# A change to a kernel

A Trainium2 kernel in raw Bass. Each change is traced through the code before it is run; then its result is given, and at the end why.

## The inputs

From the reference program:

~~~python
kernel_name = 'mk_gnn_preln_d1_gnn_r8_7d2c9c'
~~~

The reference program's inputs, by name, type and shape:

~~~text
x: float32 [6250, 128]
src: int32 [100000]
dst: int32 [100000]
edge_type_8: int32 [100000]
node_type_8: int32 [6250]
L0_gnn_Wk: float32 [2, 8, 128, 128]
L0_gnn_Wq: float32 [2, 8, 128, 128]
L0_gnn_Wv: float32 [2, 8, 128, 128]
L0_gnn_Wa: float32 [2, 8, 128, 128]
L0_gnn_pri: float32 [2, 8, 8]
L0_gnn_Watt: float32 [2, 8, 8, 16, 16]
L0_gnn_Wmsg: float32 [2, 8, 8, 16, 16]
L0_gnn_skip: float32 [2, 8]
L0_gnn_ln_g: float32 [2, 128]
L0_gnn_ln_b: float32 [2, 128]
L0_gnn_Wff: float32 [128, 128]
L0_gnn_bff: float32 [128]
~~~

## The kernel

This version passes the check below. Parts that the changes do not touch are left out, as marked.

~~~python
import concourse.bass as bass
from concourse import mybir
from contextlib import ExitStack
F32 = mybir.dt.float32
BF16 = mybir.dt.bfloat16
I32 = mybir.dt.int32
ALU = mybir.AluOpType
ACT = mybir.ActivationFunctionType
AX = mybir.AxisListType
P = 128
N = 6250
E = 100000
D = 128
H = 8
HS = D // H
TN = 8
R = 8
L = 2
NT = 50
NP = NT * P
TT = N // P + TN
# ... lines 22 to 24 left out
B = 56
U = 4
T = B * G
EP = T * P
Q = 112
K7 = T // Q
W = K7 * P
NB = 16
# ... lines 33 to 35 left out
class Signals(dict):
    def __init__(self, sem, stage):
        self.sem, self.stage = sem, stage
    def __missing__(self, name):
        self[name] = self.sem(f"{self.stage}_{name}")
        return self[name]
    def clear(self, engine):
        for x in self.values():
            engine.sem_clear(x)
def constants(nc, sb, sem, weights):
    c = {}
# ... lines 47 to 52 stand in the diff
    c["ones"] = sb("ones", [P, P])
    c["tile_mask"] = sb("tile_mask", [GH, G])
# ... lines 55 to 69 stand in the diff
            g.affine_select(out=c["ident"][:, :], in_=one[:, :], compare_op=ALU.is_equal, fill=0.0, base=0,
                            pattern=[[1, P]], channel_multiplier=-1).then_inc(made, 1)
            g.affine_select(out=c["before"][:, :], in_=one[:, :], compare_op=ALU.is_ge, fill=0.0, base=-1,
                            pattern=[[1, P]], channel_multiplier=-1).then_inc(made, 1)
            g.affine_select(out=c["head_of_feature"][:, :], in_=one[0:H, :], compare_op=ALU.is_ge, fill=0.0,
                            base=0, pattern=[[1, D]], channel_multiplier=-HS).then_inc(made, 1)
            g.affine_select(out=c["tile_mask"][:, :], in_=one[0:GH, 0:G], compare_op=ALU.is_ge, fill=0.0,
                            base=0, pattern=[[-H, G]], channel_multiplier=1).then_inc(made, 1)
            pool.wait_ge(made, 7)
            g.affine_select(out=c["head_of_feature"][:, :], in_=c["head_of_feature"][:, :], compare_op=ALU.is_ge,
                            fill=0.0, base=HS - 1, pattern=[[-1, D]], channel_multiplier=HS).then_inc(made, 1)
            g.affine_select(out=c["tile_mask"][:, :], in_=c["tile_mask"][:, :], compare_op=ALU.is_ge,
                            fill=0.0, base=H - 1, pattern=[[H, G]], channel_multiplier=-1).then_inc(made, 1)
        @block.vector
# ... lines 84 to 95 stand in the diff
    EVEN = 96
    s = Signals(sem, "lists")
    with ExitStack() as st:
        sb = lambda n, sh, d=F32: st.enter_context(nc.sbuf_tensor(n, sh, d))
        pb = lambda n, sh: st.enter_context(nc.psum_tensor(n, sh, F32))
        dsts, srcs, rels, prev = (sb(f"l_{n}", [Q, W], I32) for n in ("dst", "src", "rel", "prev"))
        lead = sb("l_lead", [1, 1], I32)
        falls, count, one = sb("l_falls", [Q, W]), sb("l_count", [Q, 1]), sb("l_one", [Q, 1])
        type_row, type_f, kind_of = sb("l_type_row", [NT, P], I32), sb("l_type_f", [NT, P]), sb("l_kind_of", [P, NT])
        one_of = sb("l_one_of", [P, TN, NT])
# ... lines 106 to 117 left out
        with nc.Block() as block:
# ... lines 119 to 185 left out
                then(v.tensor_tensor(order["at"][:, :, :], order["run"][:, :, :], order["all"][:, :, :], ALU.subtract))
                then(v.tensor_tensor(order["at"][:, :, :], order["at"][:, :, :], per_kind(shift_), ALU.add))
                then(v.tensor_tensor(flat(order["at"]), flat(order["at"]), ps_before[:, 0:TN * NT], ALU.add))
                then(v.tensor_tensor(order["at"][:, :, :], order["at"][:, :, :], one_of[:, :, :], ALU.mult))
# ... lines 190 to 201 left out
                then(v.tensor_scalar(hi_of[:, :], c["row"][:, 0:NT], float(NOWHERE), None, ALU.subtract))
# ... lines 203 to 210 left out
                then(v.tensor_copy(tile_n[:, :], c["row"][:, 0:TT]))
# ... lines 212 to 216 left out
                then(v.tensor_tensor(tab["type"][:, :, :], kind[:, :].rearrange("p (t o) -> p t o", o=1).to_broadcast([P, TT, TN]),
                                     c["type_iota"][:, :].rearrange("p (o k) -> p o k", o=1).to_broadcast([P, TT, TN]), ALU.is_equal))
# ... lines 219 to 221 left out
                then(v.tensor_copy(tab["id"][:, :], id_f[:, :]))
# ... lines 223 to 225 left out
            def _(pe):
# ... lines 227 to 234 left out
                for i in range(NT):
                    ins = t.matmul(ps_id[:, 0:2 * TT], tab["at_place"][:, i, :], numbers[:, i, :, :].rearrange("p a t -> p (a t)"),
# ... lines 237 to 241 left out
            @block.scalar
            def _(act):
                act.wait_ge(s["filled"], 7 + 2 * L)
                with nc.allow_non_contiguous_dma(reason="small weights, once"):
                    for l in range(L):
                        for i, name in enumerate(("Watt", "Wmsg")):
                            for hd in range(H):
                                at = hd % 2 * HS
                                nc.scalar.dma_start(c["bd"][l][i][hd * HS:(hd + 1) * HS, :, at:at + HS],
                                                    weights[name][l, hd].rearrange("r i o -> i r o")).then_inc(c["relations_in"], 16)
# ... lines 252 to 257 stand in the diff
def edge_sort(nc, c, sem, edge_dst, edge_key, unsorted, slots):
    s = Signals(sem, "sort")
    C1, C2 = 10, 6
    with ExitStack() as st:
        sb = lambda n, sh, d=F32: st.enter_context(nc.sbuf_tensor(f"s_{n}", sh, d))
        dst, key = sb("dst", [P, T], I32), sb("key", [P, T], I32)
        dstf, number = sb("dstf", [P, T]), sb("number", [P, T])
        after, diag, same = sb("after", [P, P]), sb("diag", [P, P]), sb("same", [P, P])
        zero, count, run = sb("zero", [P, NT]), sb("count", [P, NT]), sb("run", [P, NT])
        col, rank, total, held, place = (sb(n, [P, 1]) for n in ("col", "rank", "total", "held", "place"))
        idx, key_c, to, to1 = (sb(n, [P, 1], I32) for n in ("idx", "key_c", "to", "to1"))
# ... lines 269 to 276 left out
        with nc.Block() as block:
# ... lines 278 to 346 left out
                    nc.tensor.matmul(ps1[:, :], c["before"][:, :], run[:, NT - 1:NT], start=True, stop=True).then_inc(s["pe"], 1)
            @block.gpsimd
            def _(pool):
                g = nc.gpsimd
                at = lambda ap: bass.IndirectOffsetOnAxis(ap=ap[:, 0:1], axis=0)
# ... lines 352 to 381 left out
def edge_tables(nc, c, sem, x, edge_dst, edge_key, tab, scratch):
    s = Signals(sem, "tables")
    with ExitStack() as st:
        sb = lambda n, sh, d=F32: st.enter_context(nc.sbuf_tensor(n, sh, d))
        cur, prev, key, lo_i, hi_i = (sb(f"e_{n}", [Q, W], I32) for n in ("cur", "prev", "key", "lo_i", "hi_i"))
        start, cid, rank, keyf, lo, hi = (sb(f"e_{n}", [Q, W]) for n in ("start", "cid", "rank", "keyf", "lo", "hi"))
        base, w0 = sb("e_base", [Q, 1]), sb("e_w0", [Q, K7])
# ... lines 389 to 400 left out
        slot, slot_i = sb("e_slot", [P, NT]), sb("e_slot_i", [P, NT], I32)
# ... lines 402 to 404 left out
        ps_t = [st.enter_context(nc.psum_tensor(f"e_ps_t{u}", [P, K7 + 1, P], F32)) for u in range(2)]
        ps_h = st.enter_context(nc.psum_tensor("e_ps_h", [P, NT], F32))
        ps_s = st.enter_context(nc.psum_tensor("e_ps_s", [P, 256], F32))
        ps_slot = st.enter_context(nc.psum_tensor("e_ps_slot", [P, 512], F32))
        LOADS = 2
        TL = TT // LOADS
# ... lines 411 to 413 left out
        with nc.Block() as block:
# ... lines 415 to 474 left out
                then(v.tensor_copy(row_of[:, :, :], c["row"][:, :].rearrange("p (r o) -> p r o", o=1).to_broadcast([P, P, G])))
# ... lines 476 to 525 left out
                did(v.tensor_copy(tab["slot"][:, :], slot_f[:, :]))
                dve.wait_ge(s["rows_in"], 48)
                then(v.tensor_scalar(tab["through"][:, :], tab["pass"][:, :], 0.0, None, ALU.is_equal))
                did(v.tensor_scalar(tab["apart"][:, :], tab["through"][:, :], -1.0, 1.0, ALU.mult, ALU.add))
            @block.tensor
            def _(pe):
# ... lines 532 to 534 left out
                for i, a in enumerate((keyf, lo, hi)):
                    pe.wait_ge(s["dv"], (7, 7, 14)[i])
                    for k in range(K7):
                        last = t.transpose(ps_t[i % 2][:, k, 0:Q], a[:, k * P:(k + 1) * P], c["ident"][0:Q, 0:Q])
# ... lines 539 to 541 left out
                def count(b, u):
                    pe.wait_ge(s["hot"], b * 2 + 2)
                    for g in range(G):
                        last = t.matmul(ps_h[:, :], hot_lo[u][:, :, g], hot_hi[u][:, :, g], start=False, stop=False)
# ... lines 546 to 554 left out
                for i in range(NT):
                    last = t.matmul(ps_slot[:, 0:2 * TT], tab["at_place"][:, i, :], slots[:, i, :, :].rearrange("p a t -> p (a t)"),
# ... lines 557 to 559 left out
            def _(pool):
                g = nc.gpsimd
                g.memset(zero_b[:, :], 0.0).then_inc(s["filled"], 1)
                g.iota(n_i[:, :], [[P, NT]], base=0, channel_multiplier=1).then_inc(s["filled"], 1)
                g.memset(zero_rank[:, :], 0.0).then_inc(s["pads"], 1)
                g.memset(tab["key"][:, T:T + U * G], 0).then_inc(s["pads"], 1)
                for i in range(TT):
                    g.indirect_dma_start(out=tab["x"][:, i, :], out_offset=None, in_=x[:, :], in_offset=bass.IndirectOffsetOnAxis(ap=tab["id"][:, i:i + 1], axis=0),
                                         bounds_check=N - 1, oob_is_err=False).then_inc(x_in[i // TL], 16)
                for n in range(LOADS):
                    pool.wait_ge(x_in[n], 16 * TL)
def node_stage(nc, c, s, own, spent, l, tab, scratch, acc, weights, out):
    first, last = l == 0, l == L
# ... lines 573 to 579 stand in the diff
    def count(signals, at, times):
        turns = len(signals)
        before = l if signals is not ag_in else l - 1
        return 16 * (before * len(range(at % turns, TT, turns)) + times)
    rows_in = [s[f"rows_in{n}"] for n in range(LOADS)]
    h_out = [s[f"h_out{u}"] for u in range(NQ)]
    a_out = [s[f"a_out{u}"] for u in range(4)]
    with ExitStack() as st:
        sb = lambda n, sh, d=F32: st.enter_context(nc.sbuf_tensor(f"n{l}_{n}", sh, d))
        pb = lambda n, sh: st.enter_context(nc.psum_tensor(f"n{l}_{n}", sh, F32))
        wide = pb("wide", [P, 4, 512])
# ... lines 591 to 593 left out
        norm = [sb(f"norm{u}", [P, D]) for u in range(NQ)]
        ht = [sb(f"ht{u}", [P, P]) for u in range(2)]
        if first:
            off = sb("off", [P, TT])
# ... lines 598 to 613 stand in the diff
            q_sb = [sb(f"q_sb{u}", [P, D]) for u in range(NQ)]
            kv = [sb(f"kv{u}", [P, R, 2, D]) for u in range(KV)]
        else:
            wff, bff = sb("wff", [P, D]), sb("bff", [P, D])
# ... lines 618 to 624 stand in the diff
        def tiles(of, n):
            return of[n * TL * P:(n + 1) * TL * P, :].rearrange("(t p) d -> p t d", p=P)
        def pairs(out_):
            return out_[:, 0:2 * P].rearrange("p (a n) -> p a n", a=2)
        with nc.Block(no_gpsimd_drain=True) as block:
            @block.sync
            def _(sp):
                spent.clear(sp)
                def load(to, of, sm):
                    sp.dma_start(to, of).then_inc(sm, 16)
                if not first:
                    a_d = scratch["agg"].rearrange("(t p) d -> p t d", p=P)
                    for k in range(GROUPS):
# ... lines 638 to 643 stand in the diff
                        sp.wait_ge(s["norm"], n + 1)
                        load(scratch["h"][n * P:(n + 1) * P, :], norm[n % NQ][:, :], h_out[n % NQ])
                over(step)
                if not last:
                    for u in range(NQ):
                        sp.wait_ge(h_out[u], 16 * len(range(u, TT, NQ)))
            @block.vector
            def _(dve):
                v = nc.vector
                regs = {n: [dve.alloc_register(f"dve_{n}{l}_{k}") for k in range(4)] for n in ("kind", "kind_a")}
                if not first:
                    for u in range(AG):
                        v.memset(ag[u][:, :], 0.0).then_inc(s["blank"], 1)
                    for k in range(0, GROUPS, 2):
                        n = min(ABOUT, NT - k * ABOUT)
                        dve.wait_ge(s["sums_t"], k + 1)
                        if k >= 4:
                            dve.wait_ge(a_out[k % 4], 16 * (k // 4))
# ... lines 662 to 675 stand in the diff
                                    pri[:, :].rearrange("p (r o) -> p r o", o=1).to_broadcast([P, R, 2 * HS]),
                                    ALU.mult).then_inc(s["built"], 1)
                def kind(i, of):
                    if i % 4 == 0:
                        dve.reg_load(regs[of], tab["tile_type"][0:1, i:i + 4])
                    return dve.snap(regs[of][i % 4], min_val=0, max_val=TN - 1)
# ... lines 682 to 695 stand in the diff
                def residual(i):
                    dve.wait_ge(rows_in[i // TL], 16)
                    v.tensor_tensor(h[:, i, :], h[:, i, :], gain_in[:, :], ALU.mult).then_inc(s["h_gain"], 1)
                    dve.wait_ge(s["h_gain"], i + 1)
                    v.tensor_tensor(h[:, i, :], h[:, i, :], shift_in[:, :], ALU.add).then_inc(s["h_shift"], 1)
                def gate(i):
                    u = i % 2
                    dve.wait_ge(s["silu"], i + 1)
                    if last:
                        dve.wait_ge(s["h_shift"], i + 1)
                    else:
                        dve.wait_ge(rows_in[i // TL], 16)
                    v.tensor_tensor(act_out[u][:, :], act_out[u][:, :], h[:, i, :], ALU.subtract).then_inc(s["differ"], 1)
                def mix(i):
                    u = i % 2
                    dve.wait_ge(s["differ"], i + 1)
                    v.scalar_tensor_tensor(out=h[:, i, :], in0=act_out[u][:, :], scalar=al[:, i:i + 1], in1=h[:, i, :],
                                           op0=ALU.mult, op1=ALU.add).then_inc(s["mix"], 1)
                def statistics(i):
                    u = i % 2
                    if not first:
                        dve.wait_ge(s["mix"], i + 1)
                    if i >= 2:
                        dve.wait_ge(s["mean_var"], i - 1)
                    v.bn_stats(stats[u][:, :], xr[:, i, 0:D] if first else h[:, i, :]).then_inc(s["stats"], 1)
                def moments(i):
                    dve.wait_ge(s["stats"], i + 1)
                    v.bn_aggr(mean_var[:, i, :], stats[i % 2][:, :]).then_inc(s["mean_var"], 1)
                def variances(k):
                    four = slice(4 * k, 4 * k + 4)
                    dve.wait_ge(s["mean_var"], 4 * k + 4)
                    v.tensor_scalar(var[:, four], mean_var[:, four, 1], EPS, None, ALU.add).then_inc(s["var"], 1)
                def inverses(k):
# ... lines 729 to 731 left out
                    if first:
                        dve.wait_ge(s["rstd"], k + 1)
                        v.scalar_tensor_tensor(out=off[:, four], in0=mean_var[:, four, 0], scalar=-1.0, in1=rstd[:, four],
                                               op0=ALU.mult, op1=ALU.mult).then_inc(s["off"], 1)
                def normalise(i):
                    dve.wait_ge(s["rstd"], i // 4 + 1)
                    if i >= NQ:
                        dve.wait_ge(s["turn"], i - NQ + 1)
                        if not last:
                            dve.wait_ge(h_out[i % NQ], 16 * (i // NQ))
                    v.tensor_scalar(norm[i % NQ][:, :], h[:, i, :], mean_var[:, i, 0:1], rstd[:, i:i + 1],
# ... lines 743 to 753 stand in the diff
                    dve.wait_ge(s["y_ps"], i + 1)
                    if i >= NQ:
                        dve.wait_ge(q_put[i % NQ], count(q_put, i, i // NQ))
                    dve.wait_ge(s["biased"], i + 1)
                    v.tensor_tensor(y[i % NQ][:, :], ps_out[:, 0:D], xr[:, i, 0:D], ALU.add).then_inc(s["y"], 1)
                def biased(i):
                    if i == 0:
                        dve.wait_ge(s["xr"], 16)
                    v.tensor_tensor(xr[:, i, 0:D], xr[:, i, 0:D], bff[:, :], ALU.add).then_inc(s["biased"], 1)
                def step(i):
                    if real(i + 2) and (i + 2) % 4 == 0:
                        inverses((i + 2) // 4)
                    if real(i + 2) and not first:
# ... lines 767 to 820 stand in the diff
                        act.wait_ge(s["sums_t"], k + 1)
# ... lines 822 to 829 stand in the diff
                        act.wait_ge(s["lin"], i - 1)
                    a.activation(ag_t[i % 2][:, :], ps_ag[:, 0:P], ACT.Copy).then_inc(s["ag_t"], 1)
                def silu(i):
                    act.wait_ge(s["lin"], i + 1)
                    if i >= 2:
                        act.wait_ge(s["mix"], i - 1)
                    a.activation(act_out[i % 2][:, :], ps_lin[:, 0:D], ACT.Silu).then_inc(s["silu"], 1)
                def root(k):
                    four = slice(4 * k, 4 * k + 4)
                    act.wait_ge(s["var"], k + 1)
                    a.activation(var[:, four], var[:, four], ACT.Sqrt).then_inc(s["root"], 1)
                def normed(i):
# ... lines 842 to 845 left out
                    a.activation(norm[i % NQ][:, :], xr[:, i, 0:D], ACT.Relu, bias=off[:, i:i + 1], scale=rstd[:, i:i + 1]).then_inc(s["norm"], 1)
                def rows_turned(i):
                    act.wait_ge(s["turn"], i + 1)
                    if i >= 2:
                        act.wait_ge(s["y_ps" if last else "qkv"], i - 1)
                    if first:
                        ins = a.activation(ht[i % 2][:, :], ps_turn[:, 0:P], ACT.Copy)
                    else:
                        ins = a.activation(ht[i % 2][:, :], ps_turn[:, 0:P], ACT.Identity, bias=shift[:, 0:1], scale=gain[:, 0:1])
# ... lines 855 to 890 stand in the diff
                t = nc.tensor
                if not first:
                    for k in range(GROUPS):
                        if k >= 4:
                            pe.wait_ge(s["agg_a" if k % 2 else "agg_v"], k // 2 - 1)
                        for g in range(min(ABOUT, NT - k * ABOUT)):
                            at = (k * ABOUT + g) * P
                            ins = t.transpose(wide[:, k % 4, g * P:(g + 1) * P], acc[:, at:at + P], c["ident"][:, :])
                        ins.then_inc(s["sums_t"], 1)
                def turn_sums(i):
                    pe.wait_ge(ag_in[i % AG], count(ag_in, i, i // AG + 1))
                    if i >= 1:
                        pe.wait_ge(s["ag_t"], i)
                    t.transpose(ps_ag[:, 0:P], ag[i % AG][:, :], c["ident"][:, :]).then_inc(s["ag_ps"], 1)
                def linear(i):
                    pe.wait_ge(s["ag_t"], i + 1)
                    pe.wait_ge(s["wa_of"], i + 1)
                    if i >= 1:
                        pe.wait_ge(s["silu"], i)
                    t.matmul(ps_lin[:, 0:D], ag_t[i % 2][:, :], wa[i % 3][:, :], start=True, stop=True).then_inc(s["lin"], 1)
# ... lines 911 to 915 left out
                def project(i):
                    pe.wait_ge(s["ht"], i + 1)
                    pe.wait_ge(s["w_of"], i + 1)
                    if i >= 1:
                        pe.wait_ge(s["kv_t"], i)
# ... lines 921 to 925 left out
                def relate(i):
                    pe.wait_ge(s["kv_t"], i + 1)
                    if i == 0:
                        pe.wait_ge(s["built"], 1)
# ... lines 930 to 944 stand in the diff
                        pe.wait_ge(s["y"], i)
                    t.matmul(ps_out[:, 0:D], ht[i % 2][:, :], wff[:, :], start=True, stop=True).then_inc(s["y_ps"], 1)
                def step(i):
                    if real(i) and not last:
# ... lines 949 to 963 stand in the diff
                g = nc.gpsimd
                at = lambda ap, i: bass.IndirectOffsetOnAxis(ap=ap[:, i:i + 1], axis=0)
                def gather(i):
                    if i == 0:
                        pool.wait_ge(s["blank"], AG)
                        for u in range(4):
                            pool.wait_ge(a_out[u], 16 * len(range(u, GROUPS, 4)))
                    if i >= AG:
                        pool.wait_ge(s["ag_ps"], i - AG + 1)
                    g.indirect_dma_start(out=ag[i % AG][:, :], out_offset=None, in_=scratch["agg"][:, :], in_offset=at(tab["slot"], i),
                                         bounds_check=NP - 1, oob_is_err=False).then_inc(ag_in[i % AG], 16)
# ... lines 975 to 978 left out
                def put_kv(i):
                    pool.wait_ge(s["kv_a"], 2 * i + 2)
                    pool.wait_ge(s["kv_v"], 2 * i + 2)
                    g.indirect_dma_start(out=scratch["kv"].rearrange("(n r) d -> n (r d)", r=R), out_offset=at(tab["id"], i),
                                         in_=kv[i % KV][:, :, :, :].rearrange("p r a d -> p (r a d)"), in_offset=None,
                                         bounds_check=N - 1, oob_is_err=False).then_inc(kv_put[i % KV], 16)
                def put_out(i):
                    pool.wait_ge(s["y"], i + 1)
                    g.indirect_dma_start(out=out[:, :], out_offset=at(tab["id"], i), in_=y[i % NQ][:, :], in_offset=None,
                                         bounds_check=N - 1, oob_is_err=False).then_inc(q_put[i % NQ], 16)
                if not first:
# ... lines 990 to 997 stand in the diff
                        if last:
                            put_out(i)
                        else:
                            put_kv(i)
                over(step)
                for u in range(NQ):
                    pool.wait_ge(q_put[u], count(q_put, u, len(range(u, TT, NQ))))
# ... lines 1005 to 1011 stand in the diff
    FOUR = 4
    NF = -(-G // FOUR)
    AHEAD = 2 * U
    fours = [range(FOUR * k, min(G, FOUR * (k + 1))) for k in range(NF)]
    with ExitStack() as st:
        sb = lambda n, sh, d=F32: st.enter_context(nc.sbuf_tensor(f"g{l}_{n}", sh, d))
        pb = lambda n, sh: st.enter_context(nc.psum_tensor(f"g{l}_{n}", sh, F32))
        ids = [sb(f"ids{u}", [P, U * G], I32) for u in range(2)]
        rows = [sb(f"rows{j}", [P, G, 2 * D]) for j in range(U)]
# ... lines 1021 to 1028 left out
        before, joint, coeff, add = (sb(n, [H, G]) for n in ("before", "joint", "coeff", "add"))
# ... lines 1030 to 1032 left out
        same = sb("same", [GH, P + 1], BF16)
# ... lines 1034 to 1044 left out
        def over(engine, body, after, count=B):
# ... lines 1046 to 1061 left out
        with nc.Block(no_gpsimd_drain=True) as block:
            @block.sync
            def _(sp):
# ... lines 1065 to 1067 left out
                def ranks(b, u):
                    sp.dma_start(rank_row[u][:, :], rank_d[bass.ds(b, 1), :, :].rearrange("b o w -> (b o) w").to_broadcast([P, G * P])).then_inc(ranks_in[u], 16)
                def batch(i, j, b):
# ... lines 1071 to 1073 left out
                    for g in range(G):
                        w = windows(sp, regs, b, g)
                        sp.dma_start(qw[u][:, g, :], scratch["q"][bass.ds(w, P), :]).then_inc(q_in[u], 16)
                    if not early(b, 1):
# ... lines 1078 to 1085 stand in the diff
                def number(first, u):
                    g_.tensor_copy(ids[u][:, :], tab["key"][:, bass.ds(first * G, U * G)]).then_inc(s["ids"], 1)
                def batch(b, j, half, turn):
                    for g in range(G):
                        if g % FOUR == 0 and not early(b, U):
                            pool.wait_ge(s["sums"], (b - U) * NF + g // FOUR + 1)
                            pool.sem_inc(s["go"], 1)
                        if g == EARLY and j == U - 1:
# ... lines 1094 to 1167 left out
                    v.tensor_tensor(coeff[:, :], grown[:, 0, :], tab["through"][:, bass.ds(b * G, G)], ALU.mult).then_inc(s["chain"], 1)
# ... lines 1169 to 1223 left out
            def _(act):
                a = nc.scalar
                regs = [act.alloc_register(f"act_window{l}_{k}") for k in range(4)]
                def means(b, j, k, tiles):
                    for g in tiles:
# ... lines 1229 to 1243 left out
                        at = acc[:, bass.ds(w, 1)]
# ... lines 1245 to 1289 left out
            def _(pe):
                t = nc.tensor
                def sums(b, j, k):
# ... lines 1293 to 1297 left out
                    for g in fours[k]:
                        ins = t.matmul(ps_sum[k % 2][:, g % FOUR, :], rows[j][:, g, D:2 * D], hot[j][:, g, :], start=True, stop=True)
                    ins.then_inc(s["sums"], 1)
                def turn(b, j, k):
                    if not (early(b, 1) and k < 2):
                        pe.wait_ge(s["turned"], b * NF + k - 1)
                    for n, g in enumerate(fours[k]):
                        ins = t.transpose(ps_hot[k % 2][:, n, :], hot_t[j % 2][:, g, :], c["ident"][:, :])
                    ins.then_inc(s["turned_ps"], 1)
                def spread(i, j, b, k):
# ... lines 1308 to 1312 left out
                    for n, g in enumerate(fours[k]):
                        ins = t.matmul(ps_q[k % 2][:, n, :], hot_t[j % 2][:, g, :], qw[j % 2][:, g, :], start=True, stop=True)
# ... lines 1315 to 1355 left out
def gnn(nc: bass.Bass, x, src, dst, edge_type_8, node_type_8, Wk, Wq, Wv, Wa, pri, Watt, Wmsg, skip, ln_g, ln_b,
        Wff, bff, out):
    weights = dict(Wk=Wk, Wq=Wq, Wv=Wv, Wa=Wa, pri=pri, Watt=Watt, Wmsg=Wmsg, skip=skip, ln_g=ln_g, ln_b=ln_b,
                   Wff=Wff, bff=bff)
    dram = lambda n, sh, d=F32: nc.dram_tensor(n, sh, d, kind="Internal").ap()
    edge_dst, edge_key = dram("edge_dst", [EP + 1], I32), dram("edge_key", [EP], I32)
    scratch = dict(w0=dram("window_starts", [B * NB], I32), rank=dram("edge_rank", [EP]), agg=dram("node_agg", [NP, D]), rank16=dram("edge_rank16", [EP + G * P], BF16), new=dram("tile_new", [T], BF16),
                   pas=dram("tile_pass", [T], BF16), rows=dram("node_rows", [TT * P, D]), h=dram("node_h", [TT * P, D]),
                   q=dram("node_q", [NP, D]), kv=dram("node_kv", [N * R, 2 * D]))
    with ExitStack() as st:
        sb = lambda n, s, d=F32: st.enter_context(nc.sbuf_tensor(n, s, d))
        sem = lambda n: st.enter_context(nc.semaphore(n))
        c = constants(nc, sb, sem, weights)
# ... lines 1369 to 1375 stand in the diff
        tab["x"] = early.enter_context(nc.sbuf_tensor("node_x", [P, TT, D], F32))
        places = ExitStack()
        tab["row_b"] = places.enter_context(nc.sbuf_tensor("row_b", [P, P], BF16))
        tab["at_place"] = places.enter_context(nc.sbuf_tensor("at_place", [P, NT, P], BF16))
        tab["in_tile"] = places.enter_context(nc.sbuf_tensor("in_tile", [P, NT, TT], BF16))
        edge_lists(nc, c, sem, x, node_type_8, dst, src, edge_type_8, edge_dst, edge_key, unsorted, tab, scratch, weights)
        edge_sort(nc, c, sem, edge_dst, edge_key, unsorted, dram("dst_slots", [NP, 1]))
        edge_tables(nc, c, sem, x, edge_dst, edge_key, tab, scratch)
        places.close()
        own = lambda name, count: [sem(f"{name}{k}") for k in range(count)]
        put = dict(kv_put=own("nodes_kv_put", 3), q_put=own("nodes_q_put", 3), ag_in=own("nodes_ag_in", 4))
        nodes, edges = Signals(sem, "nodes"), Signals(sem, "edges")
        acc = None
        for l in range(L):
            node_stage(nc, c, nodes, put, edges, l, tab, scratch, acc, weights, out)
# ... lines 1391 to 1397 stand in the diff
def kernel(**inputs):
    import numpy as _np
    import concourse.bacc as _bacc
    from concourse.bass_utils import run_bass_kernel_spmd as _run
# ... lines 1402 to 1411 left out
~~~

## The check

Each version is built for the chip and then run in the instruction-level simulator with its race detector on. The run must end, and the outputs must be finite and agree with the reference within bounds. A version can fail by a data race, a semaphore race, a deadlock, NaN or inf, wrong values, a read of memory that it has not written, or a refusal by the build. The simulator fills memory that was never written with NaN and refuses most reads of bytes that still belong to an earlier tile.

## Change 1, to the kernel above

~~~diff
--- before.py
+++ after.py
@@ -47,6 +47,10 @@
     c["bd"] = [[sb(f"bd{l}_{i}", [P, R, 2 * HS]) for i in range(2)] for l in range(L)]
     c["pri"] = [sb(f"pri{l}", [P, R]) for l in range(L)]
     c["relations_in"] = sem("relations_in")
+    c["w_in"] = sem("weights_in")
+    c["w_all"], c["wa_all"] = sb("w_all", [P, TN, 3, D]), sb("wa_all", [P, TN, D])
+    c["skip"] = [sb(f"skip{l}", [P, TN]) for l in range(L)]
+    c["gain"], c["shift"] = ([sb(f"{n}{l}", [P, 1]) for l in range(L)] for n in ("gain", "shift"))
     c["ident"] = sb("ident", [P, P])
     c["row"] = sb("row_iota", [P, P])
     c["before"] = sb("before", [P, P])
@@ -55,15 +59,14 @@
     c["head_of_row"] = sb("head_of_row", [GH, H])
     c["head_of_feature"] = sb("head_of_feature", [H, D])
     c["type_iota"] = sb("type_iota", [P, TN])
-    c["type_iota_i"] = sb("type_iota_i", [P, P], I32)
     c["number_i"], c["number"] = sb("number_i", [P, 1], I32), sb("number", [P, 1])
     made, copied = sem("constants_made"), sem("constants_copied")
-    with nc.Block() as block:
+    with nc.sbuf_tensor("iota_i", [P, P], I32) as iota_i, nc.Block() as block:
         @block.gpsimd
         def _(pool):
             g = nc.gpsimd
             g.memset(c["ones"][:, :], 1.0).then_inc(made, 1)
-            g.iota(c["type_iota_i"][:, :], [[1, P]], base=0, channel_multiplier=0).then_inc(made, 1)
+            g.iota(iota_i[:, :], [[1, P]], base=0, channel_multiplier=0).then_inc(made, 1)
             g.iota(c["number_i"][:, :], [[0, 1]], base=0, channel_multiplier=1).then_inc(made, 1)
             pool.wait_ge(made, 3)
             one = c["ones"]
@@ -84,12 +87,18 @@
         def _(dve):
             dve.wait_ge(made, 9)
             nc.vector.tensor_copy(c["number"][:, :], c["number_i"][:, :]).then_inc(copied, 1)
-            nc.vector.tensor_copy(c["row"][:, :], c["type_iota_i"][:, :]).then_inc(copied, 1)
-            nc.vector.tensor_copy(c["type_iota"][:, :], c["type_iota_i"][:, 0:TN]).then_inc(copied, 1)
+            nc.vector.tensor_copy(c["row"][:, :], iota_i[:, :]).then_inc(copied, 1)
+            nc.vector.tensor_copy(c["type_iota"][:, :], iota_i[:, 0:TN]).then_inc(copied, 1)
             nc.vector.tensor_reduce(c["head_of_row"][:, :],
                                     c["ident"][0:GH, 0:GH].rearrange("p (g h) -> p h g", h=H),
                                     axis=AX.X, op=ALU.add).then_inc(copied, 1)
     return c
+def load_linears(engine, c, weights, l):
+    if l < L:
+        for n, name in enumerate(("Wk", "Wv", "Wq")):
+            engine.dma_start(c["w_all"][:, :, n, :], weights[name][l].rearrange("t i o -> i t o")).then_inc(c["w_in"], 16)
+    if l > 0:
+        engine.dma_start(c["wa_all"][:, :, :], weights["Wa"][l - 1].rearrange("t i o -> i t o")).then_inc(c["w_in"], 16)
 def edge_lists(nc, c, sem, x, ntype, dst, src, etype, edge_dst, edge_key, unsorted, tab, scratch, weights):
     full = E // W
     rest = E - full * W
@@ -252,6 +261,10 @@
                         for hd in range(H):
                             nc.scalar.dma_start(c["pri"][l][hd * HS:(hd + 1) * HS, :],
                                                 weights["pri"][l, hd:hd + 1, :].to_broadcast([HS, R])).then_inc(c["relations_in"], 16)
+                        nc.scalar.dma_start(c["skip"][l][:, :], weights["skip"][l:l + 1, :].to_broadcast([P, TN])).then_inc(c["relations_in"], 16)
+                        nc.scalar.dma_start(c["gain"][l][:, :], weights["ln_g"][l].rearrange("(d o) -> d o", o=1)).then_inc(c["relations_in"], 16)
+                        nc.scalar.dma_start(c["shift"][l][:, :], weights["ln_b"][l].rearrange("(d o) -> d o", o=1)).then_inc(c["relations_in"], 16)
+                load_linears(nc.scalar, c, weights, 0)
             @block.gpsimd
             def _(pool):
                 nc.gpsimd.memset(tab["x"][:, :, :], 0.0)
@@ -573,7 +586,7 @@
     KV, NQ, AG = 3, 3, 4
     ABOUT = 4
     GROUPS = -(-NT // ABOUT)
-    HALF_R = R * 2 * HS
+    HALF_R, HALF_D = R * 2 * HS, D // 2
     LOADS = 7
     TL = TT // LOADS
     kv_put, q_put, ag_in = own["kv_put"], own["q_put"], own["ag_in"]
@@ -598,16 +611,16 @@
         xr = tab["x"] if first else sb("xr", [P, TT, D]) if last else None
         if not first:
             h = sb("h", [P, TT, D])
-            skip, al, by_type = sb("skip", [P, TN]), sb("al", [P, TT]), sb("by_type", [P, TT, TN])
-            gain, shift = sb("gain", [P, 1]), sb("shift", [P, 1])
+            al, by_type, gates = sb("al", [P, TT]), sb("by_type", [P, TT, TN]), sb("gates", [P, TN])
+            skip, gain, shift = c["skip"][l - 1], c["gain"][l - 1], c["shift"][l - 1]
             agg = [sb(f"agg{u}", [P, ABOUT, D]) for u in range(4)]
             ag = [sb(f"ag{u}", [P, D]) for u in range(AG)]
             ag_t = [sb(f"ag_t{u}", [P, P]) for u in range(2)]
             act_out = [sb(f"act_out{u}", [P, D]) for u in range(2)]
-            wa_all = sb("wa_all", [P, TN, D])
+            wa_all = c["wa_all"]
             wa = [sb(f"wa{u}", [P, D]) for u in range(3)]
         if not last:
-            w_all = sb("w_all", [P, TN, 3, D])
+            w_all = c["w_all"]
             w_of = [sb(f"w_of{u}", [P, 3, D]) for u in range(3)]
             bd, pri = c["bd"][l], c["pri"][l]
             kv_t = [sb(f"kv_t{u}", [P, 2, P]) for u in range(2)]
@@ -618,7 +631,7 @@
             gain_in, shift_in = sb("gain_in", [P, D]), sb("shift_in", [P, D])
             y = [sb(f"y{u}", [P, D]) for u in range(NQ)]
         def over(step):
-            for i in range(-8, TT):
+            for i in range(-9, TT):
                 step(i)
         def real(i):
             return 0 <= i < TT
@@ -638,6 +651,16 @@
                         n = min(ABOUT, NT - k * ABOUT)
                         sp.wait_ge(s["agg_a" if k % 2 else "agg_v"], k // 2 + 1)
                         load(a_d[:, k * ABOUT:k * ABOUT + n, :], agg[k % 4][:, 0:n, :], a_out[k % 4])
+                        if k == 0:
+                            load(h[:, 0:TL, :], tiles(scratch["h"], 0), rows_in[0])
+                    for n in range(1, LOADS):
+                        load(h[:, n * TL:(n + 1) * TL, :], tiles(scratch["h"], n), rows_in[n])
+                if last:
+                    load(gain_in[:, :], weights["ln_g"][l - 2:l - 1, :].to_broadcast([P, D]), s["w_small"])
+                    load(shift_in[:, :], weights["ln_b"][l - 2:l - 1, :].to_broadcast([P, D]), s["w_small"])
+                    load(bff[:, :], weights["bff"].rearrange("(o d) -> o d", o=1).to_broadcast([P, D]), s["w_small"])
+                    load(wff[:, :], weights["Wff"], s["w_small"])
+                    load(xr[:, :, :], scratch["rows"].rearrange("(t p) d -> p t d", p=P), s["xr"])
                 def step(i):
                     if real(i + 2) and not last:
                         n = i + 2
@@ -662,14 +685,14 @@
                         v.tensor_copy(agg[k % 4][:, 0:n, :].rearrange("p g d -> p (g d)"), wide[:, k % 4, 0:n * D]).then_inc(s["agg_v"], 1)
                     dve.wait_ge(s["gates"], 1)
                     v.tensor_tensor(by_type[:, :, :], tab["type"][:, :, :],
-                                    skip[:, :].rearrange("p (o t) -> p o t", o=1).to_broadcast([P, TT, TN]), ALU.mult).then_inc(s["by_type"], 1)
+                                    gates[:, :].rearrange("p (o t) -> p o t", o=1).to_broadcast([P, TT, TN]), ALU.mult).then_inc(s["by_type"], 1)
                     dve.wait_ge(s["by_type"], 1)
                     v.reduce_sum(al[:, :], by_type[:, :, :], axis=AX.X).then_inc(s["al"], 1)
                     dve.wait_ge(s["al"], 1)
                 if last:
-                    dve.wait_ge(s["w_small"], 16 * 7)
+                    dve.wait_ge(s["w_small"], 16 * 4)
                 if not last:
-                    dve.wait_ge(c["relations_in"], 16 * 3 * H * L)
+                    dve.wait_ge(c["relations_in"], 16 * 3 * (H + 1) * L)
                     v.tensor_scalar(pri[:, :], pri[:, :], float(HS) ** -0.5, None, ALU.mult).then_inc(s["pri"], 1)
                     dve.wait_ge(s["pri"], 1)
                     v.tensor_tensor(bd[0][:, :, :], bd[0][:, :, :],
@@ -682,14 +705,14 @@
                 def weights_of(i):
                     k = kind(i, "kind")
                     if i == 0:
-                        dve.wait_ge(s["w"], 16 * 3)
+                        dve.wait_ge(c["w_in"], 16 * (3 + 4 * l))
                     if i >= 3:
                         dve.wait_ge(s["qkv"], i - 2)
                     v.tensor_copy(w_of[i % 3][:, :, :], w_all[:, bass.ds(k, 1), :, :].rearrange("p o a d -> p (o a) d")).then_inc(s["w_of"], 1)
                 def linear_of(i):
                     k = kind(i, "kind_a")
                     if i == 0:
-                        dve.wait_ge(s["wa"], 16)
+                        dve.wait_ge(c["w_in"], 16 * (3 + 4 * min(l, L - 1) + l // L))
                     if i >= 3:
                         dve.wait_ge(s["lin"], i - 2)
                     v.tensor_copy(wa[i % 3][:, :], wa_all[:, bass.ds(k, 1), :].rearrange("p o d -> p (o d)")).then_inc(s["wa_of"], 1)
@@ -743,11 +766,11 @@
                                     ALU.subtract, ALU.mult).then_inc(s["norm"], 1)
                 def rows_out(i, q):
                     if q == 2:
-                        dve.wait_ge(s["rel"], i + 1)
+                        dve.wait_ge(s["rel"], 2 * i + 2)
                         if i >= KV:
                             dve.wait_ge(kv_put[i % KV], count(kv_put, i, i // KV))
-                    v.tensor_copy(kv[i % KV][:, :, :, q * 32:(q + 1) * 32].rearrange("p r a f -> p a r f"),
-                                  wide[:, q, :].rearrange("p (a r f) -> p a r f", a=2, r=R)).then_inc(s["kv_v"], 1)
+                    v.tensor_copy(kv[i % KV][:, :, 1, (q - 2) * HALF_D:(q - 1) * HALF_D].rearrange("p r (t f) -> p t r f", t=2),
+                                  wide[:, q, :].rearrange("p (t r f) -> p t r f", t=2, r=R)).then_inc(s["kv_v"], 1)
                 def result(i):
                     if i == 0:
                         dve.wait_ge(s["xr"], 16)
@@ -767,54 +790,32 @@
                         normalise(i + 2)
                     if real(i + 2) and not last:
                         weights_of(i + 2)
-                    if real(i + 8) and not first:
-                        linear_of(i + 8)
-                    if last and real(i + 7):
-                        residual(i + 7)
-                    if real(i + 6) and not first:
-                        gate(i + 6)
+                    if real(i + 9) and not first:
+                        linear_of(i + 9)
+                    if last and real(i + 8):
+                        residual(i + 8)
+                    if real(i + 7) and not first:
+                        gate(i + 7)
                     if real(i) and not last:
                         rows_out(i, 2)
                     if last and real(i + 1):
                         biased(i + 1)
-                    if real(i + 6) and not first:
-                        mix(i + 6)
+                    if real(i + 7) and not first:
+                        mix(i + 7)
                     if real(i) and not last:
                         rows_out(i, 3)
-                    if real(i + 6):
-                        statistics(i + 6)
+                    if real(i + 7):
+                        statistics(i + 7)
                     if last and real(i):
                         result(i)
-                    if real(i + 6):
-                        moments(i + 6)
-                        if (i + 6) % 4 == 3:
-                            variances((i + 6) // 4)
+                    if real(i + 7):
+                        moments(i + 7)
+                        if (i + 7) % 4 == 3:
+                            variances((i + 7) // 4)
                 over(step)
             @block.scalar
             def _(act):
                 a = nc.scalar
-                def load(to, of, sm):
-                    a.dma_start(to, of).then_inc(sm, 16)
-                if not first:
-                    load(skip[:, :], weights["skip"][l - 1:l, :].to_broadcast([P, TN]), s["w_small"])
-                    load(wa_all[:, :, :], weights["Wa"][l - 1].rearrange("t i o -> i t o"), s["wa"])
-                    with nc.allow_non_contiguous_dma(reason="one word for each feature, once"):
-                        load(gain[:, :], weights["ln_g"][l - 1].rearrange("(d o) -> d o", o=1), s["w_small"])
-                        load(shift[:, :], weights["ln_b"][l - 1].rearrange("(d o) -> d o", o=1), s["w_small"])
-                if last:
-                    load(gain_in[:, :], weights["ln_g"][l - 2:l - 1, :].to_broadcast([P, D]), s["w_small"])
-                    load(shift_in[:, :], weights["ln_b"][l - 2:l - 1, :].to_broadcast([P, D]), s["w_small"])
-                    load(bff[:, :], weights["bff"].rearrange("(o d) -> o d", o=1).to_broadcast([P, D]), s["w_small"])
-                    load(wff[:, :], weights["Wff"], s["w_small"])
-                if not first:
-                    load(h[:, 0:TL, :], tiles(scratch["h"], 0), rows_in[0])
-                for n, name in enumerate(() if last else ("Wk", "Wv", "Wq")):
-                    load(w_all[:, :, n, :], weights[name][l].rearrange("t i o -> i t o"), s["w"])
-                if not first:
-                    for n in range(1, LOADS):
-                        load(h[:, n * TL:(n + 1) * TL, :], tiles(scratch["h"], n), rows_in[n])
-                if last:
-                    load(xr[:, :, :], scratch["rows"].rearrange("(t p) d -> p t d", p=P), s["xr"])
                 if not first:
                     for k in range(1, GROUPS, 2):
                         n = min(ABOUT, NT - k * ABOUT)
@@ -822,8 +823,7 @@
                         if k >= 4:
                             act.wait_ge(a_out[k % 4], 16 * (k // 4))
                         a.activation(agg[k % 4][:, 0:n, :].rearrange("p g d -> p (g d)"), wide[:, k % 4, 0:n * D], ACT.Copy).then_inc(s["agg_a"], 1)
-                    act.wait_ge(s["w_small"], 16 * (7 if last else 3))
-                    a.activation(skip[:, :], skip[:, :], ACT.Sigmoid).then_inc(s["gates"], 1)
+                    a.activation(gates[:, :], skip[:, :], ACT.Sigmoid).then_inc(s["gates"], 1)
                 def sums_turned(i):
                     act.wait_ge(s["ag_ps"], i + 1)
                     if i >= 2:
@@ -855,36 +855,36 @@
                     ins.then_inc(s["ht"], 1)
                 def rows_out(i, q):
                     if q == 0:
-                        act.wait_ge(s["rel"], i + 1)
+                        act.wait_ge(s["rel"], 2 * i + 1)
                         if i >= KV:
                             act.wait_ge(kv_put[i % KV], count(kv_put, i, i // KV))
-                    a.activation(kv[i % KV][:, :, :, q * 32:(q + 1) * 32].rearrange("p r a f -> p a r f"),
-                                 wide[:, q, :].rearrange("p (a r f) -> p a r f", a=2, r=R), ACT.Copy).then_inc(s["kv_a"], 1)
+                    a.activation(kv[i % KV][:, :, 0, q * HALF_D:(q + 1) * HALF_D].rearrange("p r (t f) -> p t r f", t=2),
+                                  wide[:, q, :].rearrange("p (t r f) -> p t r f", t=2, r=R), ACT.Copy).then_inc(s["kv_a"], 1)
                 def projected(i):
                     act.wait_ge(s["qkv"], i + 1)
                     if i >= 2:
-                        act.wait_ge(s["rel"], i - 1)
+                        act.wait_ge(s["rel"], 2 * i - 2)
                     a.activation(kv_t[i % 2][:, :, :], pairs(ps_out), ACT.Copy).then_inc(s["kv_t"], 1)
                     if i >= NQ:
                         act.wait_ge(q_put[i % NQ], count(q_put, i, i // NQ))
                     a.activation(q_sb[i % NQ][:, :], ps_out[:, 2 * P:3 * P], ACT.Copy).then_inc(s["q_sb"], 1)
                 def step(i):
-                    if real(i + 2) and (i + 2) % 4 == 0:
-                        root((i + 2) // 4)
+                    if real(i + 3) and (i + 3) % 4 == 0:
+                        root((i + 3) // 4)
                     if real(i + 2) and first:
                         normed(i + 2)
                     if real(i + 1):
                         rows_turned(i + 1)
                     if real(i) and not last:
                         rows_out(i, 0)
-                    if real(i + 7) and not first:
-                        silu(i + 7)
+                    if real(i + 8) and not first:
+                        silu(i + 8)
                     if real(i) and not last:
                         rows_out(i, 1)
                     if real(i + 1) and not last:
                         projected(i + 1)
-                    if real(i + 8) and not first:
-                        sums_turned(i + 8)
+                    if real(i + 9) and not first:
+                        sums_turned(i + 9)
                 over(step)
             @block.tensor
             def _(pe):
@@ -930,15 +930,14 @@
                         if not first:
                             pe.wait_ge(s["agg_v"], -(-GROUPS // 2))
                             pe.wait_ge(s["agg_a"], GROUPS // 2)
-                    else:
-                        pe.wait_ge(s["kv_a"], 2 * i)
-                        pe.wait_ge(s["kv_v"], 2 * i)
                     for k in range(2):
+                        if i > 0:
+                            pe.wait_ge(s["kv_v" if k else "kv_a"], 2 * i)
                         for q in range(4):
                             at = slice(q * 32, (q + 1) * 32)
-                            ins = t.matmul(wide[:, q, k * HALF_R:(k + 1) * HALF_R], kv_t[i % 2][at, k, :],
+                            ins = t.matmul(wide[:, 2 * k + q // 2, q % 2 * HALF_R:(q % 2 + 1) * HALF_R], kv_t[i % 2][at, k, :],
                                            bd[k][at, :, :].rearrange("p r f -> p (r f)"), start=True, stop=True)
-                    ins.then_inc(s["rel"], 1)
+                        ins.then_inc(s["rel"], 1)
                 def finish(i):
                     pe.wait_ge(s["ht"], i + 1)
                     if i >= 1:
@@ -949,15 +948,15 @@
                         relate(i)
                     if real(i + 1):
                         turn_rows(i + 1)
-                    if real(i + 7) and not first:
-                        linear(i + 7)
+                    if real(i + 8) and not first:
+                        linear(i + 8)
                     if real(i + 1):
                         if last:
                             finish(i + 1)
                         else:
                             project(i + 1)
-                    if real(i + 8) and not first:
-                        turn_sums(i + 8)
+                    if real(i + 9) and not first:
+                        turn_sums(i + 9)
                 over(step)
             @block.gpsimd
             def _(pool):
@@ -990,8 +989,8 @@
                     for i in range(AG - 1):
                         gather(i)
                 def step(i):
-                    if real(i + 7 + AG) and not first:
-                        gather(i + 7 + AG)
+                    if real(i + 8 + AG) and not first:
+                        gather(i + 8 + AG)
                     if real(i + 1) and not last:
                         put_q(i + 1)
                     if real(i):
@@ -1005,7 +1004,7 @@
                 if not last:
                     for u in range(KV):
                         pool.wait_ge(kv_put[u], count(kv_put, u, len(range(u, TT, KV))))
-def edge_stage(nc, c, s, rows_in, spent, l, tab, scratch, acc):
+def edge_stage(nc, c, s, rows_in, spent, l, tab, scratch, acc, weights):
     q_in = [s[f"q_in{u}"] for u in range(2)]
     ranks_in = [s[f"ranks_in{u}"] for u in range(2)]
     EARLY = 8
@@ -1078,8 +1077,10 @@
                         sp.wait_ge(s["hot_t"], b)
                     ranks(b + 1, 1 - u)
                 ranks(0, 0)
+                load_linears(sp, c, weights, l + 1)
                 over(sp, batch, None)
                 sp.wait_ge(ranks_in[0], (B // 2 + 1) * 16)
+                sp.wait_ge(c["w_in"], 16 * (3 + 4 * min(l + 1, L - 1) + (l + 1) // L))
             @block.gpsimd
             def _(pool):
                 g_ = nc.gpsimd
@@ -1369,7 +1370,7 @@
         tab = dict(key=sb("edge_key_sb", [P, T + U * G], I32), tile_type=sb("tile_type", [1, TT], I32),
                    seam=sb("seam_flags", [GH, B, P + 1], BF16),
                    w0=sb("window_starts_sb", [1, B * NB], I32), new=sb("tile_new_sb", [H, T], BF16),
-                   id=sb("node_id", [P, TT], I32), slot=sb("node_slot", [P, TT], I32), type=sb("node_type", [P, TT, TN]))
+                   id=sb("node_id", [P, TT], I32), slot=sb("node_slot", [P, TT], I32), type=sb("node_type", [P, TT, TN], BF16))
         tab["pass"], tab["through"], tab["apart"] = (sb(f"tile_{n}_sb", [H, T], BF16) for n in ("pass", "through", "apart"))
         unsorted = sb("unsorted", [1, 1], I32)
         early = ExitStack()
@@ -1391,7 +1392,7 @@
             if l == 0:
                 early.close()
                 acc = sb("acc", [P, NP])
-            edge_stage(nc, c, edges, own(f"edges{l}_rows_in", 2 * U), nodes, l, tab, scratch, acc)
+            edge_stage(nc, c, edges, own(f"edges{l}_rows_in", 2 * U), nodes, l, tab, scratch, acc, weights)
         node_stage(nc, c, nodes, put, edges, L, tab, scratch, acc, weights, out)
 _INS = ["x", "src", "dst", "edge_type_8", "node_type_8"] + ["L0_gnn_" + n for n in (
     "Wk", "Wq", "Wv", "Wa", "pri", "Watt", "Wmsg", "skip", "ln_g", "ln_b", "Wff", "bff")]
~~~

### Trace

1. The diff, in order.
 - constants: semaphore `w_in`; persistent `w_all`, `wa_all`, `skip`, `gain`, `shift`; `iota_i` becomes scoped to the block.
 - `load_linears`: 3 and/or 1 DMAs on `w_in`.
 - edge_lists: three more DMAs per layer on `relations_in`, then `load_linears(…, 0)`.
 - node_stage: `HALF_D`, `gates`, aliases into `c`; range from -9.
 - sync: takes over the loads of `h`, `gain_in`, `shift_in`, `bff`, `wff` and `xr`.
 - vector: `w_small` wait 4, `relations_in` wait, `w_in` waits, `rows_out` on banks 2 and 3, offsets +1.
 - scalar: loads removed, `rel` thresholds, offsets, banks 0 and 1.
 - tensor: `relate` bank map and two `rel` increments; offsets. Pool: gather offset.
 - edge_stage: loads the next weights, final wait. `tab["type"]` becomes BF16.

2. `w_in` totals. Layer 0 issues Wk, Wv, Wq: 48. Edge stage 0 calls with 1: 3+1 DMAs, total 112. Edge stage 1 calls with 2: Wa only, total 128. The waits: `weights_of` `16 * (3 + 4 * l)` gives 48 and 112; `linear_of` gives 112 at l=1 and 16*(3+4+1)=128 at l=2; the edge stage's last wait gives 112 and 128. Every wait is for the full sum of what has been issued, so the shared-semaphore hazard of the Trainium skill's DMA page (partial counts mixing) has no room. `w_in` is outside every `Signals`, so no `clear` resets it.

3. Can an edge-stage load overwrite weights still read? `w_all` is read by `v.tensor_copy(w_of…)` in node stage l, whose results PE and then `put_kv` consume; the end of pool's part waits all `kv_put`. The load belongs to the next block. `wa_all` likewise: its copies feed `linear`, `silu`, `mix` and so the outputs. Closed.

4. `relations_in`. Per layer: 2*8 for `bd`, 8 for `pri`, 3 new, 27 = 3*(H+1). Times L: 54 DMAs, and the wait is `16 * 3 * (H + 1) * L` = 864. `skip`, `gain` and `shift` are read by ACT only from l=1 on, while the vector engine met 864 in stage 0, in an earlier block. The removed `act.wait_ge(s["w_small"]…)` is thereby replaced. `gates` is a separate output, so `c["skip"]` is not overwritten; the vector engine waits `s["gates"]`.

5. `iota_i` is freed after the Block exits, being the outer context. Its readers are the two copies into `row` and `type_iota`, behind `made` 9. Printed later uses read `c["row"]` and `c["type_iota"]`. Closed on the printed lines.

6. Sync loads. Last stage: four loads on `w_small`, wait 64. PE's `wff` read in `finish` follows `ht`, which follows `norm`, issued by the vector engine after that wait. Could sync block the `h` loads? Its loop waits `agg_v` and `agg_a`, which depend on `sums_t` and `a_out` only, not on `rows_in`. At l=1, `scratch["h"]` is both loaded and stored: store n waits `norm` n+1, which goes back through `mix` and `gate` to `rows_in[n // TL]`. Tile 0 is stored after group 0 landed, and tile 55 after group 6. Closed.

7. Pipeline offsets, middle step i=20 at l=1. PE `linear(28)` needs `ag_t` 29 (ACT step 19), `wa_of` 29 (vector step 19) and `silu` 28 (ACT step 19). ACT `silu(28)` needs `lin` 29 (same step) and `mix` 27 (vector step 19). Vector `gate(27)` needs silu(27), ACT step 19. `turn_sums(29)` needs gather 29, pool step 17; gather(32) needs `ag_ps` 29, PE step 19. `linear_of(29)` needs `lin` 27, PE step 18. No cycle.

 First trips: step -9 runs `linear_of(0)`, `turn_sums(0)`, `sums_turned(0)`, gather(3) after the three prefetched; step -8 runs `linear(0)`, `silu(0)`, `residual(0)`; step -7 `gate(0)`. Variances k arise at i=4k-4, root at 4k-3, inverses at 4k-2, normalise(4k) at 4k-2. The last root, k=13, is at i=49. Every index 0..55 is reached.

8. `rel` now counts two per tile. Tile i: ACT waits 2i+1 (keys), vector 2i+2. `projected(i)` waits 2i-2, which is relate(i-2) finished, the former holder of `kv_t[i % 2]`. For i=2 that is 2; for i=55, 108. PE before keys of tile i waits `kv_a` 2i, before values `kv_v` 2i; each engine adds two per tile. PE writes banks 2 and 3 while ACT reads 0 and 1, so the engines stay in different banks. Start-of-stage transposes in `wide` are closed by the `agg_v` and `agg_a` waits at i=0.

9. Layout. Matmul q, k goes to bank 2k+q//2, half q%2 of 256 columns as (r, f=32). Features start at 32q = 64*(q//2)+32*(q%2). ACT bank 1 writes `kv[…, 0, 64:128]` as t, r, f; vector bank 3 writes `kv[…, 1, 64:128]`. q=3, k=1: bank 3, t=1, features 96..127. Correct. Two halves of one bank both use `start=True`; the second clears bits, not data, and nothing accumulates.

10. Do adjacent matmuls clash? q=0 reads partitions 0..31 and q=1 partitions 32..63: different row tiles, both now in bank 2k. Before, each q had its own bank. The Trainium skill's PSUM page says different row tiles may not access one bank at the same time, raising `PSUM_COLLISION` or giving wrong sums, and that software must order them. No wait stands between q=0 and q=1. On silicon this is a hazard. The columns are disjoint (0..255 and 256..511), and the same page has matmuls starting and completing in program order, so an overlap check by bytes on one queue sees nothing unordered. Whether the check models row-tile concurrency is not settled by the printed lines.

11. BF16 `type` holds 0 or 1 exactly; the multiply by fp32 `gates` goes to fp32 `by_type`, and the reduction stays fp32. Unprinted readers cannot be checked. New persistent space is about 16 KiB, moved out of the node stage; the edge stages' total cannot be formed from the printed lines.

12. Weighing: counts, slots and layouts agree throughout. The one exposed point is step 10, possible rather than certain under an instruction-level simulator; next is space in the edge stages. The riskiest new access that does close is PE's early write of banks 0 and 1, closed by `pe.wait_ge(s["kv_v" if k else "kv_a"], 2 * i)`. The forecast is a pass, with a bank conflict as the main alternative.

Verdict before the run: it passes the check (chance of passing: 66 in 100).

### Result

The version failed with a data race.

~~~text
PsumBankConflict: PSUM bank conflict (core 0): PE WRITE(n0_wide) and the earlier PE WRITE(n0_wide) both use PSUM bank 0, partitions 0-31, and nothing orders them: the earlier instruction is PE instruction #919 and engine PE is only synchronized with PE instructions through #918. PSUM collision: two Tensor Engine matmuls from different row tiles (stationary operands at SBUF partitions 0 and 32, tiling mode 32x128) write the same PSUM bank quadrant (partitions 0-127 and 0-127) without ordering. The PE array runs different row tiles of one tiling mode concurrently; on trn2 this is NRT error 1004 (PSUM_COLLISION) at 4 or more fp32 columns per matmul and silently wrong sums at 1-2 columns.
Prior Instruction I-3272 :  PE Matmult wait:S[nodes_built]>=1 out=[dt.float32@n0_wide_set:[[2048, 128], [1, 256]]] in=[dt.float32@bd0_0_set:[[256, 32], [1, 256]], dt.float32@n0_kv_t0_set:[[256, 32], [1, 128]]] start_tensor_calc=True stop_tensor_calc=True tile_size=(32, 128) tile_position=(0, 0) 
Current Instruction I-3273 :  PE Matmult out=[dt.float32@n0_wide_set+256:[[2048, 128], [1, 256]]] in=[dt.float32@bd0_0_set+8192:[[256, 32], [1, 256]], dt.float32@n0_kv_t0_set+8192:[[256, 32], [1, 128]]] start_tensor_calc=True stop_tensor_calc=True tile_size=(32, 128) tile_position=(32, 0) 
~~~

## Trying a fix

Step 10 found it: I-3272 (q=0, row tile 0) and I-3273 (q=1, row tile 32) write columns 0..255 and 256..511 of `n0_wide` bank 0 without a wait. The layout forces sharing, so the two row tiles of each bank need an order.

~~~diff
--- before.py
+++ after.py
@@ -934,8 +934,12 @@
                         if i > 0:
                             pe.wait_ge(s["kv_v" if k else "kv_a"], 2 * i)
-                        for q in range(4):
+                        for n, q in enumerate((0, 2, 1, 3)):
+                            if n == 2:
+                                pe.wait_ge(s["pair"], 2 * i + k + 1)
                             at = slice(q * 32, (q + 1) * 32)
                             ins = t.matmul(wide[:, 2 * k + q // 2, q % 2 * HALF_R:(q % 2 + 1) * HALF_R], kv_t[i % 2][at, k, :],
                                            bd[k][at, :, :].rearrange("p r f -> p (r f)"), start=True, stop=True)
+                            if n == 1:
+                                ins.then_inc(s["pair"], 1)
                         ins.then_inc(s["rel"], 1)
                 def finish(i):
~~~

Each pair, q=0 and 2, then q=1 and 3, writes two banks; the wait on `pair` puts q=1 and q=3 after both earlier matmuls. The target `2 * i + k + 1` equals the increments issued, so PE cannot block itself. Keys and values use separate banks, and the `kv_a` and `kv_v` waits order successive tiles. One semaphore is added after the change dropped two of the node stage. Later stages may still hide a fault, a moderate risk. Chance of passing: 86 in 100.

The patched version passed the check.

The pass confirms that the wait on `pair` orders the two row tiles of each bank under the check's model; it was not run on a chip. The patch cures the fault and keeps the split of keys and values. It gives up the overlap of all four row tiles within one k: q=1 also waits for q=2, which writes another bank. The printed lines show no second place with the slip.

## Why change 1 failed

The rule is the one that the message states and the Trainium skill's PSUM page supports: different row tiles of one tiling mode run concurrently and may not write one bank and quadrant at once, so software must order them, at disjoint columns too. Before the change `wide[:, q, k * HALF_R:(k + 1) * HALF_R]` gave each bank a single row tile, for which queue order is enough.

A chip would likely be harmed: the page reports error 1004 at 4 or more fp32 columns. That kernel was not run on a chip.

The trace in hindsight. Step 10 found the pair and the rule, then let it go. It reasoned that matmuls are "starting and completing in program order, so an overlap check by bytes on one queue sees nothing unordered", and left unsettled whether the check models row-tile concurrency.

Program order of starts and ends does not keep two row tiles from overlapping. The Trainium skill's TensorE page puts starts of tiles in different row groups about 4 ns apart. The patched version shows what was missing: a completion wait inside `relate`, on the same queue.

Step 12 then ranked the fault "possible rather than certain". The order of the PE stream is fixed and the pair is met in the first node stage, so under a checker with this rule it is met on every schedule. The rule was in hand, and it should have outweighed doubt about what the check models.

The recounted numbers of steps 2, 4, 7, 8 and 9 hold.

To carry over. When a change remaps the PSUM outputs of matmuls whose operands start at different 32-partition rows, list row tile against bank for each matmul. Two row tiles of one tiling mode in one bank and quadrant need ordering, even at disjoint columns and on the one PE queue.
